# A change to a kernel

A Trainium2 kernel in raw Bass. Each change is traced through the code before it is run; then its result is given, and at the end why.

## The inputs

From the reference program:

~~~python
kernel_name = 'mk_flamingo_gated_d1_seqx_r8_a310d7'
~~~

The reference program's inputs, by name, type and shape:

~~~text
x: float32 [64, 64, 128]
ctx_1024: float32 [64, 64, 128]
g_xattn: float32 [1]
g_ffn: float32 [1]
L0_xattn_Wq: float32 [1024, 128]
L0_xattn_Wk: float32 [1024, 128]
L0_xattn_Wv: float32 [1024, 128]
L0_xattn_Wu: float32 [128, 1024]
L0_xattn_bu: float32 [128]
L0_xattn_qn_w: float32 [64]
L0_xattn_qn_b: float32 [64]
L0_xattn_kn_w: float32 [64]
L0_xattn_kn_b: float32 [64]
L0_ffn_Wg: float32 [128, 8]
L0_ffn_W1: float32 [8, 128, 512]
L0_ffn_b1: float32 [8, 512]
L0_ffn_W2: float32 [8, 512, 128]
L0_ffn_b2: float32 [8, 128]
L0_ffn_Ws1: float32 [128, 512]
L0_ffn_bs1: float32 [512]
L0_ffn_Ws2: float32 [512, 128]
L0_ffn_bs2: float32 [128]
~~~

## The kernel

This version passes the check below. Parts that the changes do not touch are left out, as marked.

~~~python
import concourse.bass as bass
from concourse import mybir
from contextlib import ExitStack
F32 = mybir.dt.float32
F32R = mybir.dt.float32r
BF16 = mybir.dt.bfloat16
I32 = mybir.dt.int32
U32 = mybir.dt.uint32
ALU = mybir.AluOpType
ACT = mybir.ActivationFunctionType
AX = mybir.AxisListType
P = 128
B, S, D = 64, 64, 128
HEADS, HD = 16, 64
INNER = HEADS * HD
TOKENS = B * S
TILES = TOKENS // P
PAIRS = HEADS // 2
E, FF = 8, 512
NX = E + 1
CH = FF // P
GT = 4
GROUPS = TILES // GT
GN = GT * P
ROW = D + 1
REGION = TOKENS + P
SPARE = 8
NT = 72
LN_EPS = 1e-5
TOPK_EPS = 1e-9
SHARED = 0.1
def flamingo_block(nc, x, ctx, g_xattn, g_ffn, wqT, wkT, wvT, wuT, bu, qn_w, qn_b, kn_w, kn_b,
# ... lines 33 to 36 left out
    with ExitStack() as stack:
        def sb(name, shape, dt=F32):
            return stack.enter_context(nc.sbuf_tensor(name, shape, dt))
        def bank(name):
            return stack.enter_context(nc.psum_tensor(name, [P, 512], F32))
        def sem(name):
            return stack.enter_context(nc.semaphore(name))
# ... lines 44 to 90 left out
        BC = E * (FF + D) // P
# ... lines 92 to 131 left out
        before = sb("before", [P, P], BF16)
# ... lines 133 to 174 left out
            sem(n) for n in ("f_rank", "f_slot", "f_sent", "h_done", "act_ready", "fy_done", "f_x2"))
        ffw_ready, bias_in, bias_prep, bias_ready, gp_const, pad_ready, run0 = (
            sem(n) for n in ("ffw_ready", "bias_in", "bias_prep", "bias_ready", "gp_const", "pad_ready", "run0"))
        sc_step, sched_ready, padded = sem("sc_step"), sem("sched_ready"), sem("padded")
        r_in = [sem(f"r_in{k}") for k in range(4)]
        r_t, r_hi, r_lo, r_ix, r_h, r_act, r_ta, r_aT, r_y, r_yb = (
            sem(n) for n in ("r_t", "r_hi", "r_lo", "r_ix", "r_h", "r_act", "r_ta", "r_aT", "r_y", "r_yb"))
        r_sent = [sem(f"r_sent{k}") for k in range(4)]
        o_in, o_a, o_b = [[sem("o_in0"), sem("o_in1")], sem("o_a"), sem("o_b")]
        o_stored = sem("o_stored")
        routed = nc.dram_tensor("routed", [E * REGION + SPARE * P, ROW], F32, kind="Internal").ap()
        bias1 = nc.dram_tensor("bias1", [3, E * FF], BF16, kind="Internal").ap()
        bias2 = nc.dram_tensor("bias2", [3, E * D], BF16, kind="Internal").ap()
        results = nc.dram_tensor("results", [2 * TOKENS + 2 * E * P, D], F32, kind="Internal").ap()
        block = stack.enter_context(nc.Block())
        STEADY = range(2, TILES - 2)
        def steps(eng, step):
            for s in range(-2, STEADY.start):
                step(s, s % 2, s)
            with eng.Fori(0, len(STEADY) // 2) as i:
                for half in range(2):
                    step(2 * i + (STEADY.start + half), half, STEADY.start)
            for s in range(STEADY.stop, TILES + 1):
                step(s, s % 2, s)
        def wait_apart(eng, semaphore, value, *more):
            waits = [(semaphore, value), *more]
            for _, count in waits:
                if not isinstance(count, int):
                    eng.compute_val(count)
            eng.wait_ge(ident_ready, 1)
            for which, count in waits:
                eng.wait_ge(which, count)
        def has(s):
            return 0 <= s < TILES
        def groups(eng, group):
            group(0, 0, False)
            with eng.Fori(0, GROUPS // 2 - 1) as i:
                for half in range(2):
                    group(2 * i + (1 + half), 1 - half, False)
            group(GROUPS - 1, (GROUPS - 1) % 2, True)
        ROUTED = range(4, NT - 4)
        def row_steps(eng, step):
            for n in range(-2, ROUTED.start):
                step(n, n % 4, n)
            with eng.Fori(0, len(ROUTED) // 4) as i:
                for u in range(4):
                    step(4 * i + (ROUTED.start + u), (ROUTED.start + u) % 4, ROUTED.start)
            for n in range(ROUTED.stop, NT + 1):
                step(n, n % 4, n)
        def tile_of_sched(what, n):
            return sched_i[0:1, what, n:n + 1] if isinstance(n, int) else sched_i[0:1, what, bass.ds(n, 1)]
        def is_row_tile(n):
            return 0 <= n < NT
        def tile_of(a, t):
            return a[:, t, :] if isinstance(t, int) else a[:, bass.ds(t, 1), :].rearrange("p a d -> p (a d)")
        @block.sync
        def _(sp):
            for c in range(4):
                n = TILES // 4
                sp.dma_start(x_res[:, c * n:(c + 1) * n, :], x_v[:, c * n:(c + 1) * n, :]).then_inc(x_in, 16)
                if c == 0:
                    for t in range(2):
                        sp.dma_start(c_in[:, t, :], ctx_v[:, t, :]).then_inc(c_loaded[t], 16)
                    for n_, w in enumerate((wqT, wkT, wvT)):
                        sp.dma_start(w_raw[:, n_, :], w).then_inc(wq_in, 16)
            sp.dma_start(wu_sb[:, :, :], wuT.rearrange("(c p) n -> p c n", p=P)).then_inc(wu_in, 16)
            sp.dma_start(wg_raw[:, :], wg).then_inc(ffw_in, 16)
            sp.dma_start(w1_raw[:, 0:E, :], w1.rearrange("e h f -> h e f")).then_inc(ffw_in, 16)
            sp.dma_start(w1_raw[:, E, :], ws1).then_inc(ffw_in, 16)
            sp.dma_start(w2_sb[:, 0:E, :, :].rearrange("p e c n -> p (e c) n"),
                         w2.rearrange("e f h -> (e f) h").rearrange("(k p) n -> p k n", p=P)).then_inc(ffw_in, 16)
            sp.dma_start(w2_sb[:, E, :, :], ws2.rearrange("(c p) n -> p c n", p=P)).then_inc(ffw_in, 16)
            sp.dma_start(bs1_sb[:, :], bs1).then_inc(ffw_in, 16)
            with sp.Fori(0, TILES // 2 - 1) as i:
                for half in range(2):
                    sp.compute_val(2 * i + (half + 2))
                    wait_apart(sp, xt_done, 2 * i + (half + 1))
                    sp.dma_start(c_in[:, half, :], ctx_v[:, bass.ds(2 * i + (half + 2), 1), :].rearrange("p a d -> p (a d)")
                                 ).then_inc(c_loaded[half], 16)
            sp.wait_ge(sched_ready, 1)
            sp.wait_ge(pad_ready, 2)
            for e in range(E):
                count = sp.value_load(cnt_i[0:1, e:e + 1], min_val=0, max_val=TOKENS)
                sp.dma_start(routed[bass.ds(count + e * REGION, P), :], pad[:, e, :]).then_inc(padded, 16)
            sp.dma_start(routed[E * REGION:E * REGION + SPARE * P, :].rearrange("(k p) n -> p k n", p=P), pad[:, E:2 * E, :]).then_inc(padded, 16)
            sp.wait_ge(padded, 16 * (E + 1))
            sp.wait_ge(f_sent, 16 * 2 * GT * GROUPS)
            def step(n, q, k):
                if is_row_tile(k + 2):
                    row = sp.value_load(tile_of_sched(1, n + 2), min_val=0, max_val=E * REGION + SPARE * P - P)
                    if k + 2 >= 4:
                        sp.wait_ge(r_t, n - 1)
                        sp.wait_ge(r_ix, n - 1)
                    b4 = (q + 2) % 4
                    sp.dma_start(xs_in[:, b4, :], routed[bass.ds(row, P), :]).then_inc(r_in[b4], 16)
            row_steps(sp, step)
            for k in range(4):
                sp.wait_ge(r_sent[k], 16 * (NT // 4))
            res_v = results[0:2 * TOKENS, :].rearrange("(c t p) d -> p c t d", c=2, p=P)
            for g in range(GROUPS):
                if g >= 2:
                    sp.wait_ge(o_b, GT * (g - 1))
                for c in range(2):
                    sp.dma_start(y_in[:, g % 2, c, :, :], res_v[:, c, GT * g:GT * g + GT, :]).then_inc(o_in[g % 2], 16)
            sp.wait_ge(o_stored, 16 * GROUPS)
        @block.scalar
        def _(sc):
            for n, src in enumerate((g_xattn, g_ffn)):
                sc.dma_start(gates[:, n:n + 1], src.rearrange("(a n) -> a n", a=1).partition_broadcast(P).rearrange("p a n -> p (a n)")).then_inc(const_in, 16)
            sc.dma_start(bu_b[:, :], bu.rearrange("(a n) -> a n", a=1).partition_broadcast(P).rearrange("p a n -> p (a n)")).then_inc(const_in, 16)
            for n, src in enumerate((qn_w, qn_b, kn_w, kn_b)):
                for h in range(2):
                    sc.dma_start(lnw[h * HD:(h + 1) * HD, n:n + 1], src.rearrange("(p a) -> p a", a=1)).then_inc(const_in, 16)
            sc.dma_start(tgbs2[:, :], bs2.rearrange("(a n) -> a n", a=1).partition_broadcast(P).rearrange("p a n -> p (a n)")).then_inc(const_in, 16)
            sc.wait_ge(const_in, 12 * 16)
            nc.scalar.activation(tg[:, :], gates[:, :], ACT.Tanh).then_inc(tanh_ready, 1)
            def step(s, par, k):
                if has(k):
                    for j in range(2):
                        sc.wait_ge(qt_done, 2 * s + (j + 1))
                        nc.scalar.activation(qk_T[:, 0, 4 * j:4 * j + 4, :].rearrange("p a n -> p (a n)"), ps[6 + j][:, :],
                                             ACT.Identity, bias=lnw[:, 1:2], scale=lnw[:, 0:1]).then_inc(qT_ready, 1)
                if has(k + 1):
                    if k + 1 >= 1:
                        sc.wait_ge(ss_ready, 2 * s + 2)
                    for j in range(4):
                        sc.wait_ge(proj_done, 4 * s + (5 + j))
                        nc.scalar.activation(sq[:, j // 2, (j % 2) * 512:(j % 2) * 512 + 512], ps[j][:, :],
                                             ACT.Square, scale=HD ** -0.5).then_inc(sq_ready, 1)
                if has(k):
                    if k >= 2:
                        sc.wait_ge(o_done, 2 * s - 2)
                    for j in range(2):
                        sc.wait_ge(v_done, 2 * s + (j + 1))
                        nc.scalar.activation(v_sb[:, par, j * 512:(j + 1) * 512], ps[4 + j][:, :], ACT.Copy).then_inc(v_ready, 1)
                if has(k - 1):
                    sc.wait_ge(pt_done, 2 * s - 1)
                    nc.scalar.activation(prob_T[:, 0:4, :].rearrange("p a n -> p (a n)"), ps[6][:, :], ACT.Copy).then_inc(pt0_ready, 1)
                if has(k):
                    sc.wait_ge(sub_ready, 2 * s + 2)
                    p_all = prob[:, :, :, :].rearrange("p a b n -> p (a b n)")
                    nc.scalar.activation(p_all, p_all, ACT.Exp, scale=HD ** -0.5).then_inc(exp_ready, 1)
                if has(k - 1):
                    if k >= 2:
                        sc.wait_ge(y_done, s - 1)
                    for j in range(2):
                        sc.wait_ge(o_done, 2 * s + (j - 1))
                        nc.scalar.activation(o_T[:, :, j, :], ps[6 + j][:, :].rearrange("p (a n) -> p a n", a=PAIRS),
                                             ACT.Copy).then_inc(o_ready, 1)
                if has(k + 2):
                    sc.wait_ge(xt_done, s + 3)
                    nc.scalar.activation(xc_hi[:, par, :, :].rearrange("p a n -> p (a n)"), ps[6][:, 0:256], ACT.Copy).then_inc(xhi_ready, 1)
            steps(sc, step)
            def group(g, par, last):
                sc.wait_ge(f_t, g + 1)
                nc.scalar.activation(gT_hi, ps[6][:, :], ACT.Copy).then_inc(f_hi, 1)
                sc.wait_ge(f_dve, 15 * g + 2)
                nc.scalar.activation(gp, gp, ACT.Exp).then_inc(f_exp, 1)
                for c in range(CH):
                    sc.wait_ge(h_done, CH * g + (c + 1))
                    nc.scalar.activation(act[:, c, :], ps[c][:, :], ACT.Silu, bias=bs1_sb[:, c:c + 1]).then_inc(act_ready, 1)
            groups(sc, group)
            def row_step(n, q, k):
                par = q % 2
                if is_row_tile(k + 2):
                    if k >= 0:
                        sc.wait_ge(r_h, n + 1)
                    sc.wait_ge(r_t, n + 3)
                    nc.scalar.activation(xs_hi[:, par, :], ps[6 + par][:, 0:P], ACT.Copy).then_inc(r_hi, 1)
                if is_row_tile(k + 1):
                    if k + 1 >= 2:
                        sc.wait_ge(r_ta, n)
                    sc.wait_ge(r_h, n + 2)
                    nc.scalar.activation(hid[:, 1 - par, :], ps[1 - par][:, :], ACT.Silu).then_inc(r_act, 1)
                if is_row_tile(k - 1):
                    b4 = (q - 1) % 4
                    sc.wait_ge(r_y, n)
                    if k - 1 >= 4:
                        sc.wait_ge(r_sent[b4], 4 * (n - 1 - b4) if isinstance(n, int) else 4 * (n - (1 + b4)))
                    nc.scalar.activation(yb[:, b4, :], ps[4 + (1 - par)][:, 0:D], ACT.Copy).then_inc(r_yb, 1)
            row_steps(sc, row_step)
            for g in range(GROUPS):
                sc.wait_ge(o_b, GT * (g + 1))
                sc.dma_start(out_v[:, GT * g:GT * (g + 1), :], x_res[:, GT * g:GT * (g + 1), :]).then_inc(o_stored, 16)
        @block.gpsimd
        def _(gp_):
            nc.gpsimd.memset(ident[:, :], 0.0).then_inc(ones_ready, 1)
            gp_.wait_ge(ones_ready, 1)
            nc.gpsimd.affine_select(out=ident[:, :], in_=ident[:, :], compare_op=ALU.not_equal, fill=1.0,
                                    base=0, pattern=[[-1, P]], channel_multiplier=1).then_inc(ident_ready, 1)
            nc.gpsimd.memset(expo[:, :, :], -0.5).then_inc(expo_ready, 1)
            nc.gpsimd.memset(eps[:, :, :], LN_EPS).then_inc(expo_ready, 1)
            nc.gpsimd.iota(iot_i[:, :], pattern=[[1, E]], base=0, channel_multiplier=0).then_inc(expo_ready, 1)
            nc.gpsimd.iota(ebase_i[:, :], pattern=[[REGION, E]], base=0, channel_multiplier=0).then_inc(expo_ready, 1)
            nc.gpsimd.iota(tok_i[:, :, :], pattern=[[TOKENS, 2], [P, TILES]], base=0, channel_multiplier=1).then_inc(expo_ready, 1)
            nc.gpsimd.iota(i32s[:, 0:NT], pattern=[[1, NT]], base=0, channel_multiplier=0).then_inc(expo_ready, 1)
            nc.gpsimd.iota(i32s[:, 128:160], pattern=[[P, 32]], base=0, channel_multiplier=0).then_inc(expo_ready, 1)
            nc.gpsimd.iota(i32s[:, 200:200 + 2 * E], pattern=[[P, 2 * E]], base=2 * TOKENS, channel_multiplier=1).then_inc(expo_ready, 1)
            nc.gpsimd.memset(ones_b[:, :], 1.0).then_inc(expo_ready, 1)
            nc.gpsimd.memset(before[:, :], 1.0).then_inc(expo_ready, 1)
            gp_.wait_ge(expo_ready, 10)
            nc.gpsimd.tensor_copy(iot[:, :], iot_i[:, :]).then_inc(gp_const, 1)
            nc.gpsimd.tensor_copy(ebase[:, :], ebase_i[:, :]).then_inc(gp_const, 1)
            nc.gpsimd.tensor_copy(tile_n[:, :], i32s[:, 0:NT]).then_inc(gp_const, 1)
# ... lines 379 to 400 left out
            for n in range(3):
                at = slice(32 * n, 32 * n + 1)
                gp_.dma_start(b1_parts[at, :, :].rearrange("p e n -> p (e n)"), bias1[n:n + 1, :]).then_inc(bias_ready, 16)
                gp_.dma_start(b2_parts[at, :, :].rearrange("p e n -> p (e n)"), bias2[n:n + 1, :]).then_inc(bias_ready, 16)
            def step(s, par, k):
                if has(k + 2):
                    gp_.wait_ge(mv_ready, s + 3)
                    nc.gpsimd.tensor_tensor(xv_eps[:, :], mv[:, 1:2], eps[:, 0, 0:1], ALU.add).then_inc(xve_ready, 1)
                    gp_.wait_ge(xve_ready, s + 3)
                    nc.gpsimd.tensor_tensor(x_rstd[:, :], xv_eps[:, :], expo[:, 0, 0:1], ALU.pow).then_inc(xrs_ready, 1)
                if has(k + 1):
                    for n in range(2):
                        gp_.wait_ge(ss_ready, 2 * s + (3 + n))
                        nc.gpsimd.tensor_tensor(var_eps[:, n, :], ss[:, n, :], eps[:, n, :], ALU.add).then_inc(ve_ready, 1)
                        gp_.wait_ge(ve_ready, 2 * s + (3 + n))
                        nc.gpsimd.tensor_tensor(rstd[:, n, :], var_eps[:, n, :], expo[:, n, :], ALU.pow).then_inc(rstd_ready, 1)
                if has(k):
                    gp_.wait_ge(rinv_ready, s + 1)
                    pv = prob[:, :, :, :].rearrange("p a b n -> p (a b) n")
                    nc.gpsimd.tensor_tensor(pv, pv, rinv[:, :].unsqueeze(2).to_broadcast([P, 2 * PAIRS, S]), ALU.mult).then_inc(p_ready, 1)
            steps(gp_, step)
            gp_.wait_ge(ffw_in, 6 * 16)
            nc.gpsimd.tensor_copy(w1_hi[:, :, :], w1_raw[:, :, :]).then_inc(ffw_ready, 1)
            nc.gpsimd.tensor_copy(wg_hi[:, :], wg_raw[:, :]).then_inc(ffw_ready, 1)
            gp_.wait_ge(ffw_ready, 2)
            nc.gpsimd.tensor_tensor(w1_lo[:, :, :], w1_raw[:, :, :], w1_hi[:, :, :].bitcast(F32), ALU.subtract).then_inc(ffw_ready, 1)
            nc.gpsimd.tensor_tensor(wg_lo[:, :], wg_raw[:, :], wg_hi[:, :].bitcast(F32), ALU.subtract).then_inc(ffw_ready, 1)
            def norm2(g):
                gp_.wait_ge(f_mv, GT * g + GT)
                nc.gpsimd.tensor_tensor(gve[:, :], gmv[:, :, 1], eps[:, 0, 0:GT], ALU.add).then_inc(f_ve, 1)
                gp_.wait_ge(f_ve, g + 1)
                nc.gpsimd.tensor_tensor(grs[:, :], gve[:, :], expo[:, 0, 0:GT], ALU.pow).then_inc(f_rs, 1)
            def group(g, par, last):
                if not last:
                    norm2(g + 1)
                wait_apart(gp_, f_slot, g + 1, (f_row, 2 * g + 2))
                for c in range(2):
                    for j in range(GT):
                        gp_.indirect_dma_start(out=routed[:, :], out_offset=bass.IndirectOffsetOnAxis(ap=slot[:, par, c, j:j + 1], axis=0),
                                               in_=rows[:, par, c, j, :], in_offset=None).then_inc(f_sent, 16)
            gp_.wait_ge(y_done, TILES)
            nc.gpsimd.memset(pad[:, :, :], 0.0).then_inc(pad_ready, 1)
            gp_.wait_ge(pad_ready, 1)
            nc.gpsimd.tensor_copy(pad[:, :, D].bitcast(I32), i32s[:, 200:200 + 2 * E]).then_inc(pad_ready, 1)
            norm2(0)
            groups(gp_, group)
            def row_step(n, q, k):
                if is_row_tile(k - 1):
                    b4 = (q - 1) % 4
                    wait_apart(gp_, r_yb, n)
                    gp_.indirect_dma_start(out=results[:, :], out_offset=bass.IndirectOffsetOnAxis(ap=xs_ix[:, b4:b4 + 1], axis=0),
                                           in_=yb[:, b4, :], in_offset=None).then_inc(r_sent[b4], 16)
            row_steps(gp_, row_step)
        @block.vector
        def _(ve):
            ve.wait_ge(wq_in, 48)
            for n in range(2):
                nc.vector.tensor_reduce(w_mean[:, n, :], w_raw[:, n, :].rearrange("p (h d) -> p h d", h=HEADS), AX.X, ALU.add).then_inc(wprep, 1)
            ve.wait_ge(wprep, 2)
            nc.vector.tensor_scalar(w_mean[:, :, :], w_mean[:, :, :], 1.0 / HD, None, ALU.mult).then_inc(wprep, 1)
            ve.wait_ge(wprep, 3)
            for n in range(2):
                wv_ = w_raw[:, n, :].rearrange("p (h d) -> p h d", h=HEADS)
                nc.vector.tensor_tensor(wv_, wv_, w_mean[:, n, :].unsqueeze(2).to_broadcast([P, HEADS, HD]), ALU.subtract).then_inc(wprep, 1)
            ve.wait_ge(wprep, 5)
            nc.vector.tensor_copy(w_hi[:, :, :], w_raw[:, :, :]).then_inc(wprep, 1)
            ve.wait_ge(wprep, 6)
            nc.vector.tensor_tensor(w_lo[:, :, :], w_raw[:, :, :], w_hi[:, :, :].bitcast(F32), ALU.subtract).then_inc(w_ready, 1)
            ve.wait_ge(tanh_ready, 1)
            nc.vector.tensor_scalar(tgbu[:, :], bu_b[:, :], tg[:, 0:1], None, ALU.mult).then_inc(tgbu_ready, 1)
            ve.wait_ge(x_in, 64)
            def step(s, par, k):
                if has(k + 2):
                    if k + 2 >= 1:
                        ve.wait_ge(xn_ready, s + 2)
                    xt = x_res[:, s + 2, :] if isinstance(s, int) else x_res[:, bass.ds(s + 2, 1), :].rearrange("p a d -> p (a d)")
                    nc.vector.bn_stats(bn6[:, :], xt).then_inc(bn_done, 1)
                    wait_apart(ve, bn_done, s + 3)
                    nc.vector.bn_aggr(mv[:, :], bn6[:, :]).then_inc(mv_ready, 1)
                if has(k):
                    for j in range(2):
                        ve.wait_ge(kt_done, 2 * s + (j + 1))
                        nc.vector.tensor_scalar(qk_T[:, 1, 4 * j:4 * j + 4, :].rearrange("p a n -> p (a n)"), ps[6 + j][:, :],
                                                lnw[:, 2:3], lnw[:, 3:4], ALU.mult, ALU.add).then_inc(kT_ready, 1)
                if has(k + 2):
                    ve.wait_ge(xrs_ready, s + 3)
                    if k + 2 >= 1:
                        ve.wait_ge(xt_done, s + 2)
# ... lines 489 to 529 left out
                if has(k - 1):
                    ve.wait_ge(y_done, s)
                    xs = x_res[:, s - 1, :] if isinstance(s, int) else x_res[:, bass.ds(s - 1, 1), :].rearrange("p a d -> p (a d)")
                    if k >= 2:
                        ve.wait_ge(x1_ready, s - 1)
# ... lines 535 to 537 left out
            ve.wait_ge(tgbu_ready, 1)
            steps(ve, step)
            ve.wait_ge(x1_ready, TILES)
            nc.vector.tensor_scalar(tg01[:, :], tg[:, 1:2], SHARED, None, ALU.mult).then_inc(run0, 1)
            nc.vector.memset(run[:, 0, :], 0.0).then_inc(run0, 1)
            nc.vector.memset(rows3[:, :], 0.0).then_inc(run0, 1)
            ve.wait_ge(run0, 3)
            for n in range(3):
                nc.vector.memset(rows3[32 * n:32 * n + 1, :], 1.0).then_inc(rows3_ready, 1)
            nc.vector.tensor_scalar(tgbs2[:, :], tgbs2[:, :], tg01[:, 0:1], None, ALU.mult).then_inc(run0, 1)
            ve.wait_ge(run0, 4)
            ve.wait_ge(gp_const, 5)
            def norm2(g, par, reused=False):
                for j in range(GT):
                    nc.vector.bn_stats(gb6[:, j, :], tile_of(x_res, GT * g + j)).then_inc(f_bn, 1)
                for j in range(GT):
                    wait_apart(ve, f_bn, GT * g + (j + 1))
                    nc.vector.bn_aggr(gmv[:, j, :], gb6[:, j, :]).then_inc(f_mv, 1)
                ve.wait_ge(f_rs, g + 1)
                if reused:
                    ve.wait_ge(f_sent, 2 * GT * 16 * (g - 1))
                for j in range(GT):
                    nc.vector.tensor_scalar(rows[:, par, 0, j, 0:D], tile_of(x_res, GT * g + j), gmv[:, j, 0:1], grs[:, j:j + 1],
                                            ALU.subtract, ALU.mult).then_inc(f_xn, 1)
            def group(g, par, last):
                ve.wait_ge(f_xn, GT * g + GT)
                nc.vector.tensor_copy(rows[:, par, 1, :, 0:D], rows[:, par, 0, :, 0:D]).then_inc(f_row, 1)
                dest = tok_i[:, :, GT * g:GT * g + GT] if isinstance(g, int) else tok_i[:, :, bass.ds(GT * g, GT)]
                nc.vector.tensor_copy(rows[:, par, :, :, D].bitcast(I32), dest).then_inc(f_row, 1)
                ve.wait_ge(f_hi, g + 1)
# ... lines 568 to 572 left out
                nc.vector.tensor_tensor(gp, lg, gm.unsqueeze(2).to_broadcast([P, GT, E]), ALU.subtract).then_inc(f_dve, 1)
                if not last:
                    norm2(g + 1, 1 - par, not (isinstance(g, int) and g == 0))
                ve.wait_ge(f_exp, g + 1)
                nc.vector.tensor_reduce(gs, gp, AX.X, ALU.add).then_inc(f_dve, 1)
# ... lines 578 to 588 left out
                ve.wait_ge(f_dve, 15 * g + 6)
                nc.vector.tensor_scalar(gs, gs, TOPK_EPS, None, ALU.add).then_inc(f_dve, 1)
                ve.wait_ge(f_dve, 15 * g + 7)
                nc.vector.reciprocal(gs, gs).then_inc(f_dve, 1)
# ... lines 593 to 596 left out
                ve.wait_ge(f_dve, 15 * g + 10)
                wt = wtok[:, GT * g:GT * g + GT, :] if isinstance(g, int) else wtok[:, bass.ds(GT * g, GT), :]
                nc.vector.tensor_scalar(wt, gw, tg[:, 1:2], None, ALU.mult).then_inc(f_ab2, 1)
                for c in range(2):
                    nc.vector.tensor_tensor(oh[:, c, :, :], iot[:, :].unsqueeze(1).to_broadcast([P, GT, E]),
# ... lines 602 to 606 left out
                for j in range(2, GT + 1):
                    ve.wait_ge(f_dve, 15 * g + (10 + j))
                    nc.vector.tensor_tensor(chosen[:, 1, j, :] if j < GT else total[:, :], chosen[:, 1, j - 1, :], chosen[:, 0, j - 1, :],
                                            ALU.add).then_inc(f_dve, 1)
                ve.wait_ge(f_rank, g + 1)
# ... lines 612 to 620 left out
                nc.vector.tensor_reduce(slotf, hit, AX.X, ALU.add).then_inc(f_c, 1)
                ve.wait_ge(f_c, 6 * g + 6)
                nc.vector.tensor_copy(slot[:, par, :, :], slotf).then_inc(f_slot, 1)
                ve.wait_ge(fy_done, g + 1)
                xg = x_res[:, GT * g:GT * g + GT, :] if isinstance(g, int) else x_res[:, bass.ds(GT * g, GT), :]
                xg = xg.rearrange("p j d -> p (j d)")
                nc.vector.scalar_tensor_tensor(y8, ps[4][:, :], tg01[:, 0:1], xg, ALU.mult, ALU.add).then_inc(f_x2, 1)
                ve.wait_ge(f_x2, 2 * g + 1)
                nc.vector.tensor_tensor(xg.rearrange("p (j d) -> p j d", j=GT), y8.rearrange("p (j d) -> p j d", j=GT),
                                        tgbs2[:, :].unsqueeze(1).to_broadcast([P, GT, D]), ALU.add).then_inc(f_x2, 1)
            norm2(0, 0)
            groups(ve, group)
            ve.wait_ge(f_c, 6 * GROUPS)
            chain = [0]
            def link(ins):
                chain[0] += 1
                ins.then_inc(sc_step, 1)
                ve.wait_ge(sc_step, chain[0])
            cnt = run[:, GROUPS % 2, :]
            link(nc.vector.tensor_copy(cnt_i[:, :], cnt))
            link(nc.vector.tensor_tensor(big[:, 1:E, :], big[:, 0, :].unsqueeze(1).to_broadcast([P, E - 1, 32]),
                                         cnt[:, 1:E].unsqueeze(2).to_broadcast([P, E - 1, 32]), ALU.is_lt))
            link(nc.vector.tensor_scalar(big[:, 0, :], big[:, 0, :], cnt[:, 0:1], None, ALU.is_lt))
            link(nc.vector.tensor_reduce(nt[:, :], big[:, :, :], AX.X, ALU.add))
            link(nc.vector.tensor_copy(cum[:, 0, :], nt[:, :]))
            src = 0
            for sh in (1, 2, 4):
                link(nc.vector.tensor_copy(cum[:, 1 - src, 0:sh], cum[:, src, 0:sh]))
                link(nc.vector.tensor_tensor(cum[:, 1 - src, sh:E], cum[:, src, sh:E], cum[:, src, 0:E - sh], ALU.add))
                src = 1 - src
            link(nc.vector.tensor_tensor(past[:, :, :], tile_n[:, :].unsqueeze(2).to_broadcast([P, NT, E]),
                                         cum[:, src, :].unsqueeze(1).to_broadcast([P, NT, E]), ALU.is_ge))
            link(nc.vector.tensor_reduce(sched[:, 0, :], past[:, :, :], AX.X, ALU.add))
            link(nc.vector.tensor_tensor(past[:, :, :], past[:, :, :], nt[:, :].unsqueeze(1).to_broadcast([P, NT, E]), ALU.mult))
            link(nc.vector.tensor_reduce(sched[:, 1, :], past[:, :, :], AX.X, ALU.add))
            link(nc.vector.tensor_tensor(sched[:, 1, :], tile_n[:, :], sched[:, 1, :], ALU.subtract))
            link(nc.vector.tensor_scalar(sched[:, 2, :], sched[:, 0, :], float(REGION), None, ALU.mult))
            link(nc.vector.tensor_scalar(sched[:, 1, :], sched[:, 1, :], float(P), None, ALU.mult))
            link(nc.vector.tensor_tensor(sched[:, 1, :], sched[:, 1, :], sched[:, 2, :], ALU.add))
            link(nc.vector.tensor_scalar(sched[:, 0, :], sched[:, 0, :], float(E - 1), None, ALU.min))
            nc.vector.tensor_copy(sched_i[:, :, :], sched[:, 0:2, :]).then_inc(sched_ready, 1)
            def row_step(n, q, k):
                par = q % 2
                if is_row_tile(k + 1):
                    b4 = (q + 1) % 4
                    ve.wait_ge(r_in[b4], 4 * (n + (1 - b4)) + 16)
                    if k + 1 >= 4:
                        ve.wait_ge(r_sent[b4], 4 * (n + (1 - b4)))
                    nc.vector.tensor_copy(xs_ix[:, b4:b4 + 1], xs_in[:, b4, D:ROW].bitcast(I32)).then_inc(r_ix, 1)
                if is_row_tile(k + 2):
                    ve.wait_ge(r_hi, n + 3)
                    nc.vector.tensor_tensor(xs_lo[:, par, :], ps[6 + par][:, 0:P], xs_hi[:, par, :].bitcast(F32), ALU.subtract).then_inc(r_lo, 1)
                if is_row_tile(k):
                    if k >= 2:
                        ve.wait_ge(r_y, n - 1)
                    ve.wait_ge(r_ta, n + 1)
                    nc.vector.tensor_copy(hid_T[:, par, :], ps[2 + par][:, :]).then_inc(r_aT, 1)
            row_steps(ve, row_step)
            for g in range(GROUPS):
                ve.wait_ge(o_in[g % 2], 32 * (g // 2 + 1))
                for j in range(GT):
                    t = GT * g + j
                    nc.vector.scalar_tensor_tensor(x_res[:, t, :], y_in[:, g % 2, 0, j, :], wtok[:, t, 0:1], x_res[:, t, :],
                                                   ALU.mult, ALU.add).then_inc(o_a, 1)
                for j in range(GT):
                    t = GT * g + j
                    ve.wait_ge(o_a, t + 1)
                    nc.vector.scalar_tensor_tensor(x_res[:, t, :], y_in[:, g % 2, 1, j, :], wtok[:, t, 1:2], x_res[:, t, :],
                                                   ALU.mult, ALU.add).then_inc(o_b, 1)
        @block.tensor
        def _(pe):
            pe.wait_ge(ident_ready, 1)
            pe.wait_ge(w_ready, 1)
            pe.wait_ge(wu_in, 16)
            def project(out_bank, par, src, w, cols):
                nc.tensor.matmul(out_bank, xc_hi[:, par, src, :], w_hi[:, w, cols], start=True, stop=False)
                nc.tensor.matmul(out_bank, xc_hi[:, par, src, :], w_lo[:, w, cols], start=False, stop=False)
                return nc.tensor.matmul(out_bank, xc_lo[:, par, src, :], w_hi[:, w, cols], start=False, stop=True)
            def step(s, par, k):
                cols = (slice(0, 512), slice(512, 1024))
                if has(k):
                    pe.wait_ge(qn_ready, 4 * s + 4)
                    if has(k + 1):
                        pe.wait_ge(xlo_ready, s + 2)
                    if k >= 2:
                        pe.wait_ge(o_ready, 2 * s - 2)
                        pe.wait_ge(y_read, s - 1)
                    for n, (done, free) in enumerate(((qt_done, None), (kt_done, qT_ready))):
                        for j in range(2):
                            if free is not None:
                                pe.wait_ge(free, 2 * s + (j + 1))
                            for a in range(4):
# ... lines 713 to 715 left out
                if has(k + 1):
                    if not has(k):
                        pe.wait_ge(xlo_ready, s + 2)
                    opar = 1 - par
# ... lines 720 to 772 left out
                if has(k - 1):
                    pe.wait_ge(o_ready, 2 * s)
                    for p in range(PAIRS):
                        last = nc.tensor.matmul(ps[7][:, 0:D], o_T[:, p, :, :].rearrange("p b n -> p (b n)"), wu_sb[:, p, :],
                                                start=(p == 0), stop=(p == PAIRS - 1))
                    last.then_inc(y_done, 1)
            steps(pe, step)
            pe.wait_ge(ffw_ready, 4)
            pe.wait_ge(y_read, TILES)
            def group(g, par, last):
                pe.wait_ge(f_xn, GT * g + GT)
                for j in range(GT):
                    last_ = nc.tensor.transpose(ps[6][:, j * P:(j + 1) * P], rows[:, par, 0, j, 0:D], ident[:, :])
                last_.then_inc(f_t, 1)
                pe.wait_ge(f_lo, g + 1)
                for j in range(GT):
                    for n, (a, w) in enumerate(((gT_lo, wg_lo), (gT_lo, wg_hi), (gT_hi, wg_lo), (gT_hi, wg_hi))):
                        last_ = nc.tensor.matmul(ps[7][:, j * E:(j + 1) * E], a[:, j * P:(j + 1) * P], w[:, :], start=(n == 0), stop=(n == 3))
                last_.then_inc(f_lg, 1)
                for c in range(CH):
                    fs = slice(c * P, (c + 1) * P)
                    nc.tensor.matmul(ps[c][:, :], w1_hi[:, E, fs], gT_hi, start=True, stop=False)
                    nc.tensor.matmul(ps[c][:, :], w1_hi[:, E, fs], gT_lo, start=False, stop=False)
                    nc.tensor.matmul(ps[c][:, :], w1_lo[:, E, fs], gT_hi, start=False, stop=True).then_inc(h_done, 1)
                for c in range(CH):
                    pe.wait_ge(act_ready, CH * g + (c + 1))
                for j in range(GT):
                    for c in range(CH):
                        last_ = nc.tensor.matmul(ps[4][:, j * D:(j + 1) * D], act[:, c, j * P:(j + 1) * P], w2_sb[:, E, c, :],
                                                 start=(c == 0), stop=(c == CH - 1))
                last_.then_inc(fy_done, 1)
                pe.wait_ge(f_dve, 15 * g + 15)
                for j in range(GT):
                    out_j = ps[7][:, 128 + j * E:128 + (j + 1) * E]
                    nc.tensor.matmul(out_j, before[:, :], chosen[:, 0, j, :], start=True, stop=(j == 0))
                    if j > 0:
                        nc.tensor.matmul(out_j, ones_b[:, :], chosen[:, 1, j, :], start=False, stop=True)
                nc.tensor.matmul(ps[7][:, 256:256 + E], ones_b[:, :], total[:, :], start=True, stop=True).then_inc(f_rank, 1)
            groups(pe, group)
            pe.wait_ge(sched_ready, 1)
            pe.wait_ge(bias_ready, 96)
            pe.wait_ge(rows3_ready, 3)
            def row_step(n, q, k):
                par = q % 2
                if is_row_tile(k + 1):
                    e_in = pe.value_load(tile_of_sched(0, n + 1), min_val=0, max_val=E - 1)
                if is_row_tile(k - 1):
                    e_out = pe.value_load(tile_of_sched(0, n - 1), min_val=0, max_val=E - 1)
                if is_row_tile(k + 1):
                    pe.wait_ge(r_lo, n + 2)
                    if k + 1 >= 2:
                        pe.wait_ge(r_act, n)
                    h = ps[1 - par][:, :]
                    def of(w):
                        return w[:, bass.ds(e_in, 1), :].rearrange("p a n -> p (a n)")
                    nc.tensor.matmul(h, rows3[:, :], of(b1_parts), start=True, stop=False)
                    nc.tensor.matmul(h, xs_hi[:, 1 - par, :], of(w1_hi), start=False, stop=False)
                    nc.tensor.matmul(h, xs_hi[:, 1 - par, :], of(w1_lo), start=False, stop=False)
                    nc.tensor.matmul(h, xs_lo[:, 1 - par, :], of(w1_hi), start=False, stop=True).then_inc(r_h, 1)
                if is_row_tile(k + 2):
                    b4 = (q + 2) % 4
                    pe.wait_ge(r_in[b4], 4 * (n + (2 - b4)) + 16)
                    if k + 2 >= 2:
                        pe.wait_ge(r_lo, n + 1)
                    nc.tensor.transpose(ps[6 + par][:, 0:P], xs_in[:, b4, 0:D], ident[:, :]).then_inc(r_t, 1)
                if is_row_tile(k - 1):
                    pe.wait_ge(r_aT, n)
                    if k - 1 >= 2:
                        pe.wait_ge(r_yb, n - 2)
                    y = ps[4 + (1 - par)][:, 0:D]
                    nc.tensor.matmul(y, rows3[:, :], b2_parts[:, bass.ds(e_out, 1), :].rearrange("p a n -> p (a n)"), start=True, stop=False)
                    w2e = w2_sb[:, bass.ds(e_out, 1), :, :].rearrange("p a c n -> p (a c) n")
                    for c in range(CH):
                        last_ = nc.tensor.matmul(y, hid_T[:, 1 - par, c * P:(c + 1) * P], w2e[:, c, :], start=False, stop=(c == CH - 1))
                    last_.then_inc(r_y, 1)
                if is_row_tile(k):
                    pe.wait_ge(r_act, n + 1)
                    if k >= 2:
                        pe.wait_ge(r_aT, n - 1)
                    for c in range(CH):
                        last_ = nc.tensor.transpose(ps[2 + par][:, c * P:(c + 1) * P], hid[:, par, c * P:(c + 1) * P], ident[:, :])
                    last_.then_inc(r_ta, 1)
            row_steps(pe, row_step)
_INS = ['x', 'ctx_1024', 'g_xattn', 'g_ffn', 'L0_xattn_Wq', 'L0_xattn_Wk', 'L0_xattn_Wv', 'L0_xattn_Wu', 'L0_xattn_bu',
        'L0_xattn_qn_w', 'L0_xattn_qn_b', 'L0_xattn_kn_w', 'L0_xattn_kn_b', 'L0_ffn_Wg', 'L0_ffn_W1', 'L0_ffn_b1',
        'L0_ffn_W2', 'L0_ffn_b2', 'L0_ffn_Ws1', 'L0_ffn_bs1', 'L0_ffn_Ws2', 'L0_ffn_bs2']
_TRANSPOSED = ('L0_xattn_Wq', 'L0_xattn_Wk', 'L0_xattn_Wv', 'L0_xattn_Wu')
_BY_HIDDEN_UNIT = ('L0_ffn_bs1',)
def kernel(**inputs):
    import numpy as np
    import concourse.bacc as bacc
    from concourse.bass_utils import run_bass_kernel_spmd
    nc = bacc.Bacc("TRN2", target_bir_lowering=False, num_devices=1)
    arrays, args = {}, []
    for name in _INS:
        a = np.asarray(inputs[name])
        if name in _TRANSPOSED:
            a = a.T
        if name in _BY_HIDDEN_UNIT:
            a = a.reshape(-1, P).T
        a = np.ascontiguousarray(a)
        arrays[f"in_{name}"] = a
        args.append(nc.dram_tensor(f"in_{name}", a.shape, mybir.dt.from_np(a.dtype), kind="ExternalInput").ap())
    args.append(nc.dram_tensor("out_x", [B, S, D], F32, kind="ExternalOutput").ap())
    flamingo_block(nc, *args)
    r = run_bass_kernel_spmd(nc, [arrays], core_ids=[0])
    return r.results[0]["out_x"]
~~~

## The check

Each version is built for the chip and then run in the instruction-level simulator with its race detector on. The run must end, and the outputs must be finite and agree with the reference within bounds. A version can fail by a data race, a semaphore race, a deadlock, NaN or inf, wrong values, a read of memory that it has not written, or a refusal by the build. The simulator fills memory that was never written with NaN and refuses most reads of bytes that still belong to an earlier tile.

## Change 1, to the kernel above

~~~diff
--- before.py
+++ after.py
@@ -213,14 +213,15 @@
                     group(2 * i + (1 + half), 1 - half, False)
             group(GROUPS - 1, (GROUPS - 1) % 2, True)
         ROUTED = range(4, NT - 4)
+        RU = 8
         def row_steps(eng, step):
             for n in range(-2, ROUTED.start):
-                step(n, n % 4, n)
-            with eng.Fori(0, len(ROUTED) // 4) as i:
-                for u in range(4):
-                    step(4 * i + (ROUTED.start + u), (ROUTED.start + u) % 4, ROUTED.start)
+                step(n, n % 4, n, n + 2)
+            with eng.Fori(0, len(ROUTED) // RU) as i:
+                for u in range(RU):
+                    step(RU * i + (ROUTED.start + u), (ROUTED.start + u) % 4, ROUTED.start, u)
             for n in range(ROUTED.stop, NT + 1):
-                step(n, n % 4, n)
+                step(n, n % 4, n, n - ROUTED.stop)
         def tile_of_sched(what, n):
             return sched_i[0:1, what, n:n + 1] if isinstance(n, int) else sched_i[0:1, what, bass.ds(n, 1)]
         def is_row_tile(n):
@@ -259,7 +260,7 @@
             sp.dma_start(routed[E * REGION:E * REGION + SPARE * P, :].rearrange("(k p) n -> p k n", p=P), pad[:, E:2 * E, :]).then_inc(padded, 16)
             sp.wait_ge(padded, 16 * (E + 1))
             sp.wait_ge(f_sent, 16 * 2 * GT * GROUPS)
-            def step(n, q, k):
+            def step(n, q, k, u):
                 if is_row_tile(k + 2):
                     row = sp.value_load(tile_of_sched(1, n + 2), min_val=0, max_val=E * REGION + SPARE * P - P)
                     if k + 2 >= 4:
@@ -334,7 +335,7 @@
                     sc.wait_ge(h_done, CH * g + (c + 1))
                     nc.scalar.activation(act[:, c, :], ps[c][:, :], ACT.Silu, bias=bs1_sb[:, c:c + 1]).then_inc(act_ready, 1)
             groups(sc, group)
-            def row_step(n, q, k):
+            def row_step(n, q, k, u):
                 par = q % 2
                 if is_row_tile(k + 2):
                     if k >= 0:
@@ -444,7 +445,7 @@
             nc.gpsimd.tensor_copy(pad[:, :, D].bitcast(I32), i32s[:, 200:200 + 2 * E]).then_inc(pad_ready, 1)
             norm2(0)
             groups(gp_, group)
-            def row_step(n, q, k):
+            def row_step(n, q, k, u):
                 if is_row_tile(k - 1):
                     b4 = (q - 1) % 4
                     wait_apart(gp_, r_yb, n)
@@ -659,7 +660,7 @@
             link(nc.vector.tensor_tensor(sched[:, 1, :], sched[:, 1, :], sched[:, 2, :], ALU.add))
             link(nc.vector.tensor_scalar(sched[:, 0, :], sched[:, 0, :], float(E - 1), None, ALU.min))
             nc.vector.tensor_copy(sched_i[:, :, :], sched[:, 0:2, :]).then_inc(sched_ready, 1)
-            def row_step(n, q, k):
+            def row_step(n, q, k, u):
                 par = q % 2
                 if is_row_tile(k + 1):
                     b4 = (q + 1) % 4
@@ -812,16 +813,20 @@
             pe.wait_ge(sched_ready, 1)
             pe.wait_ge(bias_ready, 96)
             pe.wait_ge(rows3_ready, 3)
-            def row_step(n, q, k):
+            expert = {}
+            def row_step(n, q, k, u):
                 par = q % 2
                 if is_row_tile(k + 1):
                     e_in = pe.value_load(tile_of_sched(0, n + 1), min_val=0, max_val=E - 1)
+                    expert[u + 1] = e_in
                 if is_row_tile(k - 1):
-                    e_out = pe.value_load(tile_of_sched(0, n - 1), min_val=0, max_val=E - 1)
+                    e_out = expert[u - 1] if u >= 2 else None
+                    if e_out is None:
+                        e_out = pe.value_load(tile_of_sched(0, n - 1), min_val=0, max_val=E - 1)
+                if is_row_tile(k):
+                    pe.wait_ge(r_act, n + 1)
                 if is_row_tile(k + 1):
                     pe.wait_ge(r_lo, n + 2)
-                    if k + 1 >= 2:
-                        pe.wait_ge(r_act, n)
                     h = ps[1 - par][:, :]
                     def of(w):
                         return w[:, bass.ds(e_in, 1), :].rearrange("p a n -> p (a n)")
@@ -832,12 +837,10 @@
                 if is_row_tile(k + 2):
                     b4 = (q + 2) % 4
                     pe.wait_ge(r_in[b4], 4 * (n + (2 - b4)) + 16)
-                    if k + 2 >= 2:
-                        pe.wait_ge(r_lo, n + 1)
                     nc.tensor.transpose(ps[6 + par][:, 0:P], xs_in[:, b4, 0:D], ident[:, :]).then_inc(r_t, 1)
                 if is_row_tile(k - 1):
                     pe.wait_ge(r_aT, n)
-                    if k - 1 >= 2:
+                    if not is_row_tile(k):
                         pe.wait_ge(r_yb, n - 2)
                     y = ps[4 + (1 - par)][:, 0:D]
                     nc.tensor.matmul(y, rows3[:, :], b2_parts[:, bass.ds(e_out, 1), :].rearrange("p a n -> p (a n)"), start=True, stop=False)
@@ -846,9 +849,6 @@
                         last_ = nc.tensor.matmul(y, hid_T[:, 1 - par, c * P:(c + 1) * P], w2e[:, c, :], start=False, stop=(c == CH - 1))
                     last_.then_inc(r_y, 1)
                 if is_row_tile(k):
-                    pe.wait_ge(r_act, n + 1)
-                    if k >= 2:
-                        pe.wait_ge(r_aT, n - 1)
                     for c in range(CH):
                         last_ = nc.tensor.transpose(ps[2 + par][:, c * P:(c + 1) * P], hid[:, par, c * P:(c + 1) * P], ident[:, :])
                     last_.then_inc(r_ta, 1)
~~~

### Trace

1. Hunks in order.
 - (a) `RU = 8`; `row_steps` unrolls by 8 rather than 4 and passes a fourth argument `u`.
 - (b) to (e) sync, scalar, gpsimd and vector callbacks accept `u`; their bodies are unchanged.
 - (f) Tensor: the dict `expert` keeps each `e_in`; `e_out` is taken from it when `u >= 2`. `r_act >= n+1` moves to the head of the step; `r_act >= n` is dropped.
 - (g) Before the transpose into `ps[6 + par]`, the wait `r_lo >= n+1` is dropped.
 - (h) Before y in `ps[4 + (1 - par)]`, `r_yb >= n-2` stays only when `not is_row_tile(k)`.
 - (i) Before the transposes into `ps[2 + par]`, the waits on `r_act` (moved) and `r_aT >= n-1` (dropped) go.

2. Loop coverage. `ROUTED` is `range(4, 68)`, length 64, so 8 trips of 8. Trip 0 gives n = 4..11, trip 3 gives n = 28..35, trip 7 gives n = 60..67; the epilogue starts at 68. The slot argument `(4 + u) % 4` must equal n % 4: n = 8i + 4 + u, and 8i + 4 is a multiple of 4. The largest schedule index in the loop is 67 + 2 = 69, below 72. No tile is skipped or repeated.

3. Symbolic counts with the new stride. `4 * (n + (2 - b4)) + 16` for tile m = n+2 equals 16·(m//4) + 16. At n = 11, m = 13, b4 = 1: 4·12 + 16 = 64, the fourth DMA on `r_in[1]` (tiles 1, 5, 9, 13). Correct. `r_sent` waits have the same form.

4. Does `expert[u - 1]` name tile n-1? A store at `u` holds tile n+1 under `u+1`, so key `u-1` was stored two steps earlier for tile (n-2)+1 = n-1.
 - Prologue: n = -1 has u = 1 and stores tile 0 at key 2; n = 1 has u = 3 and reads key 2, which is tile 0. At n = 3, u = 5 reads key 4, tile 2.
 - Loop: u = 0 and 1 reload, so no value crosses the back edge. u = 2 reads key 1, stored at u = 0 in the same trip; u = 7 reads key 6, stored at u = 5.
 - Epilogue: n = 68 and 69 reload. n = 70 reads key 1 (tile 69), n = 71 reads key 2 (tile 70, from n = 69), n = 72 reads key 3 (tile 71, from n = 70).
 Every key exists and belongs to the current straight-line section.

5. Can the held value go stale or run out of registers? Each `value_load` makes its own value, and an expert index lives over three steps, so about three are live at once. Loads per eight steps drop from 16 to 10. Wait counts are distinct per step but used near one another. The printed lines show no register limit being approached.

6. Can the early `r_act >= n+1` deadlock? At n = 0 it needs the activation of tile 0, in ACT step -1. That step first does `xs_hi` of tile 1, needing `r_t >= 2`, given by PE step -1; then `r_h >= 1`, also PE step -1. For a middle n = 20: tile 20's Silu in ACT step 19 needs `r_ta >= 19` (tile 18, PE step 18) and `r_h >= 21` (PE step 19); `xs_hi` of tile 21 needs `r_t >= 22` (PE step 19) and `r_h >= 20`. The earlier yb of tile 17 needs `r_y >= 18`, PE step 18. Its `r_sent` wait concerns tile 13. All of these precede PE step 20. At n = 71, tile 71's Silu needs `r_h >= 72` from PE step 70. No cycle appears.

7. Dropped `r_act >= n`: the h of tile n+1 overwrites bank 1-par, last read by the Silu of tile n-1. `r_act >= n+1` now comes first and is stronger. At n = -1 and 0 no earlier routed tile used the bank.

8. Dropped `r_lo >= n+1`: bank 6+par was read for tile n by ACT (`r_hi`) and then DVE (`r_lo`). The h block of the same step waits `r_lo >= n+2`, and DVE had waited `r_hi` before its subtract. Whenever tile n+2 exists and n >= 0, tile n+1 exists too, so that wait is present. At n = -2 and -1 there is no earlier routed tile in the bank. At n = 69 the last transpose is covered by `r_lo >= 71`.

9. Dropped `r_aT >= n-1`: bank 2+par held tile n-2. Earlier in the same step the y block waits `r_aT >= n`, for every n >= 1. At n = 2 it is 2, where 1 was needed. The transposes also read `hid[:, par]`, ready by `r_act >= n+1` at the head.

10. Dropped `r_yb >= n-2`, the sharpest place. Bank 4+(1-par) held y of tile n-3, copied by ACT into `yb`. Is that read finished before the y of tile n-1 starts? ACT does yb of tile n-3 at the end of its step n-2; the Silu of tile n follows in step n-1. PE has waited `r_act >= n+1`, which that Silu raises on completion. At n = 20: yb of tile 17 is in ACT step 18, Silu of tile 20 in step 19.

11. Is ACT issue order enough there? The Trainium skill's PSUM page states that ScalarE and VectorE queues are strict FIFO and that engine-attached updates fire on completion; the ScalarE page describes a pipelined evaluator. The later Silu, 512 columns against 128, thus finishes after the copy that it follows. Further, the Silu could start only after its own waits.
 Would the detector credit such an order? An existing dependency gives evidence: gpsimd reads `xs_ix` of tile n-1 after only `r_yb >= n`. That chain goes through `r_y`, `r_aT` and DVE's later hid_T copy; no link waits `r_ix` of that tile, because sync waits it only for the DMA of a later tile. So the increment of an engine's later compute instruction already stands for its earlier write. The same relation on ACT carries the new case.

12. Tail of that hunk. At n = 72, `is_row_tile(72)` is false, so `r_yb >= 70` is waited, releasing tile 69's bank 5 for tile 71. At n = 71 the head wait `r_act >= 72` comes after yb of tile 68 in ACT order. At n = 1 and 2 the banks have no previous routed tile.

13. Side effects on the other engines. `xs_hi` rewrite still waits `r_h`, `hid` waits `r_ta`, `hid_T` waits `r_y`, and `xs_in` waits `r_t` and `r_ix`. Their producers keep the same increments in the same order. Accumulation flags and operands are untouched, so values stay as before.

14. Weighing. The left-out lines lie outside the changed row phase. The riskiest access is the y matmul into banks 4 and 5 without `r_yb`; it is closed by `pe.wait_ge(r_act, n + 1)` together with ACT's FIFO order, and the final step keeps its own `r_yb` wait. The remaining small doubt is over the detector's treatment of that order and over registers in the longer body. The forecast is that the check passes.

Verdict before the run: it passes the check (chance of passing: 88 in 100).

### Result

The version passed the check.

## Why change 1 passed

A near version failed with a data race:

~~~text
PsumBankConflict: PSUM bank conflict (core 0): PE WRITE(ps5) and the earlier Activation READ(ps5) both use PSUM bank 5, partitions 0-31, and nothing orders them: the earlier instruction is Activation instruction #691 and engine PE is only synchronized with Activation instructions through #690.
Prior Instruction I-1065 : ACT Activation wait:S[r_sent1]>=272 out=[dt.float32@spo_set+1152:[[2064, 128], [1, 128]]] in=[dt.float32@ps5_set:[[512, 128], [1, 128]], 0, 1, 0] func=ActivationFunctionType.Copy  update:S[r_yb]++1
[cut]
~~~

From that version to this one:

~~~diff
--- before.py
+++ after.py
@@ -841,4 +841,6 @@
                 if is_row_tile(k - 1):
                     pe.wait_ge(r_aT, n)
+                    if not is_row_tile(k):
+                        pe.wait_ge(r_yb, n - 2)
                     y = ps[4 + (1 - par)][:, 0:D]
                     nc.tensor.matmul(y, rows3[:, :], b2_parts[:, bass.ds(e_out, 1), :].rearrange("p a n -> p (a n)"), start=True, stop=False)
~~~

The easiest place to break is the write of y into banks 4 and 5 once `pe.wait_ge(r_yb, n - 2)` is gone from most steps. The y of tile n-1 overwrites the bank that ACT copied into `yb` for tile n-3.

For row tiles, `pe.wait_ge(r_act, n + 1)` covers this. ACT copies tile n-3 in its step n-2 and runs the Silu of tile n in step n-1, so the awaited increment comes from a later ACT instruction. The message supplies the rule: PE is "synchronized with Activation instructions through" a number, so the increment of a later compute instruction stands for that engine's earlier compute instructions. The skill's PSUM page gives ScalarE a strict FIFO.

At n = 72 there is no tile 72, so no `r_act` wait. The last one, `r_act >= 72` at n = 71, is met by the Silu of tile 71 in ACT step 70. In that step the Silu precedes the `yb` copy of tile 69. The near version's message names that copy: `r_sent1>=272` equals 4·(70-1-1), reading ps5, #691, with PE synchronized only through #690, likely that Silu. `r_aT >= 72` does not pass through the copy either.

The differing lines, `if not is_row_tile(k):` and `pe.wait_ge(r_yb, n - 2)`, wait for `r_yb >= 70`, the increment of tile 69's copy.

The trace in hindsight. The forecast was right. 

Steps 10 and 12 decided it: the first covers the row tiles through `r_act`, the second finds that n = 72 lacks that wait and relies on `r_yb >= 70` for bank 5. The near version's message names exactly that pair.

Step 11 argued by analogy that the detector credits an ACT increment for earlier ACT instructions, and step 14 kept a small doubt about it. The "through #690" wording and the pass settle that for the simulator. The pass also settles step 14's doubt about registers in the longer body. Step 11's claim that the Silu finishes after the copy on a chip is not run. No step rested on left-out instructions, though the row buffers and the `ps` banks are declared in left-out lines.

To carry over. When a wait on one semaphore is replaced by a wait on another semaphore of the same engine, check that the awaited instruction comes after the protected read in that engine's order, and check separately the last pipeline steps where the replacing wait is conditioned away.
